# A change to a kernel

A Trainium2 kernel in raw Bass. Each change is traced through the code before it is run; then its result is given, and at the end why.

## The inputs

From the reference program:

~~~python
kernel_name = 'mk_xattn_ffn_d2_seqx_r8_3b5448'
~~~

The reference program's inputs, by name, type and shape:

~~~text
x: float32 [4, 256, 512]
ctx_4096: float32 [4, 1601, 512]
L0_xattn_Wq_d: float32 [512, 64]
L0_xattn_W_qk: float32 [64, 512]
L0_xattn_Wkv_d: float32 [512, 32]
L0_xattn_Wv_u: float32 [32, 512]
L0_ffn_weight_q: int32 [512, 512]
L0_ffn_scale: float32 [512, 4]
L0_ffn_zero_point: float32 [512, 4]
L0_ffn_bias: float32 [512]
L1_xattn_Wq: float32 [1536, 512]
L1_xattn_Wk: float32 [384, 512]
L1_xattn_Wv: float32 [384, 512]
L1_xattn_Wo: float32 [512, 1536]
L1_ffn_W: float32 [512, 512]
L1_ffn_b: float32 [512]
L1_ffn_A: float32 [512, 32]
L1_ffn_Bmat: float32 [32, 512]
L1_ffn_LiMEs: float32 [8, 32]
~~~

## The kernel

This version passes the check below. Parts that the changes do not touch are left out, as marked.

~~~python
from contextlib import ExitStack
import concourse.bass as bass
from concourse import mybir
F32 = mybir.dt.float32
F32R = mybir.dt.float32r
I32 = mybir.dt.int32
ALU = mybir.AluOpType
ACT = mybir.ActivationFunctionType
AX = mybir.AxisListType.X
ds = bass.ds
P = 128
BANK = 512
B, T, D = 4, 256, 512
# ... lines 14 to 19 left out
H1, KV1, HD1 = 16, 4, 96
S1 = float(HD1) ** -0.5
G = 4
NG = H0 // G
GC = G * T
QT = GC // P
# ... lines 26 to 68 left out
def shift_rows(dve, rows, turned, negid):
    return dve.tensor_tensor(rows.rearrange("p (j m) -> p j m", j=QT),
                             turned.rearrange("p (o m) -> p o m", o=1).broadcast_to([QT, QT, P]),
                             negid[:, :].rearrange("p (j o) -> p j o", o=1).broadcast_to([QT, QT, P]), ALU.mult)
def build(nc, A, out):
# ... lines 74 to 82 left out
    with ExitStack() as ctx:
# ... lines 84 to 86 left out
        negid = sb("negid", [QT, QT])
# ... lines 88 to 109 left out
def context_products(nc, A, ident, negid, ps, ln, wkvh, wkvl, wqh, wql, w0T, w1T, bias0, wqd, wqk, wvu, xa, cq,
# ... lines 111 to 120 left out
    with ExitStack() as ctx:
# ... lines 122 to 159 left out
        def groups(n):
# ... lines 161 to 167 left out
            order = [("k", n, 0), ("c", n - 1), ("k", n, 1), ("k", n, 2)]
            for t, g in enumerate(tiles):
                order += [g] + [("w", w) for w in ws[t:t + 1]]
            if n == N - 3:
                order += [("x", 0), ("x", 1)]
            if n == N - 2:
                order += [("cq",)]
            return order
# ... lines 176 to 189 left out
        order = list(at)
# ... lines 191 to 198 left out
        def transfers(n, per):
            return 16 * sum(per + (TILES[m % NP] == 4) for m in range(n % 2, n + 1, 2))
        def w_loads(w):
            return 16 * sum(1 for u in range(w % NW, w + 1, NW) if not F_0 <= u < F_1)
# ... lines 203 to 285 left out
        def _(pool):
# ... lines 287 to 296 left out
            ready.link(pool.affine_select(out=negid[:, :], in_=negid[:, :], compare_op=ALU.not_equal, fill=-1.0,
                                          base=0, pattern=[[-1, QT]], channel_multiplier=1))
        @block.tensor
        def _(pe):
            def open_bank(g):
                n = at[g][0]
                if n >= 4:
                    pe.wait_ge(*read(order[n - 4]))
                return bank_of(g)
            def turn(n):
# ... lines 307 to 309 left out
                pe.wait_ge(ctx_in[s], 16 * sum(1 + (TILES[m % NP] == 4) for m in range(s, n + 1, 3)))
# ... lines 311 to 399 left out
        def _(act):
# ... lines 401 to 418 left out
            def piece_hi(n):
# ... lines 420 to 422 left out
                for half in range(2):
                    act.wait_ge(tp, DC * n + 2 * half + 2)
                    src = ps[:, 2 * half * BANK:(2 * half + 2) * BANK].rearrange("p (c m) -> p c m", c=2)
                    act.copy(xh[:, n % 2, 2 * half:2 * half + 2, 0:k], src[:, :, 0:k]).then_inc(xh_done, 1)
            def weight(w):
                src = bank_of(("w", w)).rearrange("p (c m) -> p c m", c=DC)
                if w < F_0:
# ... lines 430 to 432 left out
                    act.copy(dst, src).then_inc(w_hi, 1)
                elif w < F_1:
                    act.wait_ge(*turned(("w", w)))
                    act.copy(w0T[:, :, (w - F_0) * P:(w - F_0 + 1) * P], src).then_inc(done["act"], 1)
                elif w >= F_O:
# ... lines 438 to 440 left out
                    act.copy(wo_out[:, w % 2, 0, :], bank_of(("w", w))[0:HD1, :]).then_inc(w_hi, 1)
            def keys_copy(n, j):
                if j % 2 == 0:
# ... lines 444 to 447 left out
                    act.copy(kst[:, k % 4, 0:SIZES[n % NP]], bank_of(g)[:, 0:SIZES[n % NP]]).then_inc(done["act"], 1)
            def values_copy(n, t):
                if t % 2:
# ... lines 451 to 455 left out
                    act.copy(vst[0:m, n % 2, :, t, :], bank_of(g)[0:m, HD0:WV].rearrange("p (k e) -> p k e", e=HD1))
                    act.copy(cn[0:m, n % 2, t, :].rearrange("p (r e) -> p r e", r=3),
                             bank_of(g)[0:m, 0:HD0].rearrange("p (o e) -> p o e", o=1).broadcast_to([m, 3, HD0]))\
                        .then_inc(done["act"], 1)
            def c_copy(n):
# ... lines 461 to 463 left out
                act.copy(cs[:, n % 2, 0:SIZES[n % NP]], bank_of(("c", n))[0:C0, 0:SIZES[n % NP]]).then_inc(c_hi, 1)
            for n in range(N + 1):
                for g in groups(n):
                    if g[0] == "w":
                        weight(g[1])
                        if g[1] == 0:
                            piece_hi(0)
                            act.wait_ge(w_d, 16)
                            act.copy(wkvh[:, :, WK:WK + HD0], wd[:, :, :]).then_inc(wd_hi, 1)
# ... lines 473 to 478 left out
                    elif g[0] == "x":
                        act.wait_ge(*turned(g))
                        act.copy(xaT[:, 2 * g[1]:2 * g[1] + 2, :], bank_of(g).rearrange("p (c m) -> p c m", c=2))\
                            .then_inc(done["act"], 1)
                    elif g[0] == "cq":
                        act.wait_ge(*turned(g))
                        act.copy(cq[:, :], bank_of(g)[0:LQ, 0:T]).then_inc(done["act"], 1)
# ... lines 486 to 572 left out
def latent_attention_and_ffn(nc, A, ident, negid, ps, ln, wkvh, wkvl, wqh, wql, w0T, bias0, wqd, wqk, wvu, xa, cq,
                             cst_scr, cv_scr, q_scr, k_scr, v_scr, x_scr):
    S = B * NG
# ... lines 576 to 579 left out
    NI = QT * len(cuts)
# ... lines 581 to 587 left out
    with ExitStack() as ctx:
# ... lines 589 to 598 left out
        cst = sb("cst", [HD1 + QT, 2, NC + 1], F32R)
        cv = sb("cv", [P, 2, KT, 64])
        ast = sb("ast", [HD1 + QT, H0 * T], F32R)
        pr = sb("pr", [P, NPR, GC])
        osb = sb("osb", [P, BANK])
        pm = sb("pm", [P, QT, len(cuts)])
        mx = sb("mx", [P, QT])
# ... lines 606 to 614 left out
        s_mm, exp_done, av_mm, o_done = sem("scores"), sem("probs"), sem("values"), sem("o_copied")
# ... lines 616 to 623 left out
        def maxima(s, first, end):
            return [("max", s, i) for i in range(first, end)] if s < S else []
        def beside(s):
# ... lines 627 to 646 left out
            main, ahead = [], maxima(s + 2, 0, LEAD)
            for i in range(LEAD, NI):
                main += extra.get(i, []) + maxima(s + 1, i, i + 1)
            if s + 1 == S:
                return main, [], tail
            return main, [("row", s + 1)] + ahead[:LEAD // 2], tail + ahead[LEAD // 2:]
        def before():
            out = [("a", 0, 0), ("a", 0, 1)] + maxima(0, 0, 2)
            for hp in range(2, 8):
                out += [("a", 0, hp)] + maxima(0, 5 * hp - 8, 5 * hp - 3)
            return out + [("row", 0)] + maxima(1, 0, LEAD)
        def after():
            e = B - 1
            return [("raise", S - 1), ("xt", e, 0, 0), ("xt", e, 0, 1), ("ffn", e, 0), ("ffn", e, 1),
# ... lines 661 to 685 left out
        def items():
            yield from before()
            for s in range(S):
# ... lines 689 to 694 left out
        at, order, count = {}, [], {"act": 0, "dve": 0}
        for g in items():
            count[last_reader(g)] += g[0] != "row"
            at[g] = (len(order), count[last_reader(g)])
            order.append(g)
# ... lines 700 to 760 left out
        def _(pool):
            ready = Chain(pool, const, 0)
            ready.link(pool.memset(cst[0:HD1, :, NC:NC + 1].bitcast(F32), 0.0))
            ready.link(pool.memset(cst[HD1:HD1 + QT, :, :].bitcast(F32), 1.0))
# ... lines 765 to 767 left out
        def _(pe):
            def scores(s, kt):
# ... lines 770 to 774 left out
                for half in range(2):
                    if 2 * n + half >= SB:
                        pe.wait_ge(exp_done, 2 * n + half - SB + 1)
                    mm = pe.matmul(bank((2 * n + half) % SB)[0:keys[kt], :],
                                   cst[0:HD1 + QT, b % 2, kt * P:kt * P + keys[kt]],
                                   ast[:, g * GC + half * BANK:g * GC + (half + 1) * BANK], start=True, stop=True)
                    mm.then_inc(s_mm, 1)
            def values(s, kt):
                n, b = s * KT + kt, s // NG
                if kt == 0 and s:
                    pe.wait_ge(o_done, s)
# ... lines 786 to 819 left out
            def ring_item(g):
                n, out = at[g][0], bank_of(g)
                if n >= RB:
                    pe.wait_ge(*read(order[n - RB]))
# ... lines 824 to 835 left out
                elif g[0] == "row":
                    pe.wait_ge(mxr_done, g[1] + 1)
                    mm = pe.transpose(out[0:QT, 0:P], mx[:, :], ident[:, :])
                elif g[0] == "raise":
                    pe.wait_ge(o_done, g[1] + 1)
# ... lines 841 to 874 left out
            for s in range(S):
# ... lines 876 to 885 left out
        def _(act):
# ... lines 887 to 894 left out
            def copy_o(s):
# ... lines 896 to 898 left out
                act.copy(osb[:, :], bank(OB)).then_inc(o_done, 1)
            def ring_item(g):
# ... lines 901 to 904 left out
                if g[0] == "xat":
                    act.copy(xaT[:, 2 * g[2]:2 * g[2] + 2, :], src.rearrange("p (c m) -> p c m", c=2)).then_inc(done["act"], 1)
                elif g[0] == "cq":
                    act.copy(cq[:, :], src[0:LQ, 0:T]).then_inc(done["act"], 1)
                elif g[0] == "a":
                    act.copy(ast[0:HD1, g[2] * BANK:(g[2] + 1) * BANK], src[0:HD1, :]).then_inc(ahi, 1)
                elif g[0] == "xt":
                    dst = (xth if g[2] else xT)[:, 2 * g[3]:2 * g[3] + 2, :]
                    act.copy(dst, src.rearrange("p (c m) -> p c m", c=2)).then_inc(xth_done if g[2] else done["act"], 1)
                else:
# ... lines 915 to 917 left out
                    if u < NQ:
                        act.copy(qst[:, u % 2, 0, :].bitcast(F32R), src).then_inc(qhi, 1)
                    elif u < NQ + NKL:
                        n = T if u == NQ + NKL - 1 else 2 * T
                        act.copy(qst[:, u % 2, 0, 0:n], src[:, 0:n]).then_inc(done["act"], 1)
                    else:
                        act.copy(latent_values()[:, :, u - NQ - NKL, :],
# ... lines 925 to 927 left out
            for s in range(S):
# ... lines 929 to 939 left out
        def _(dve):
# ... lines 941 to 974 left out
            def ring_item(g):
# ... lines 976 to 990 left out
                elif g[0] == "row":
                    grp = g[1] % NG
                    dve.wait_ge(*turned(g))
                    shift_rows(dve, ast[HD1:HD1 + QT, grp * GC:(grp + 1) * GC], src[0:QT, 0:P], negid).then_inc(row_done, 1)
# ... lines 995 to 1011 left out
                    else:
                        dve.wait_ge(xth_done, 2 * g[1] + g[3] + 1)
                        dve.tensor_tensor(xtl[:, cols, :], src.rearrange("p (c m) -> p c m", c=2), xth[:, cols, :],
                                          ALU.subtract).then_inc(done["dve"], 1)
                elif g[0] == "ffn":
                    _, e, t = g
                    xs = x[:, e % 2, t, :]
                    dve.wait_ge(*turned(g))
                    dve.tensor_tensor(xs, src, xs, ALU.add).then_inc(done["dve"], 1)
                    dve.wait_ge(*read(g))
                    chain.link(dve.tensor_tensor(xs, xs, bias0[:, :], ALU.add))
                    if t == TT - 1:
                        normalise(e, 1)
                else:
                    _, e, u = g
                    dve.wait_ge(qhi, NQ * e + u + 1)
                    dve.tensor_tensor(qst[:, u % 2, 1, :].bitcast(F32R), src, qst[:, u % 2, 0, :], ALU.subtract)\
                        .then_inc(done["dve"], 1)
            for g in to_read:
                ring_item(g)
def grouped_attention(nc, A, ident, negid, ps, ln, q_scr, k_scr, v_scr, x_scr, y_scr, z_scr, wo_scr, w1T, h8all, dlall):
    S = B * KV1
    KT = KT1
    keys = [P] * (KT - 1) + [NK - (KT - 1) * P]
    cuts = widths(NK, 4)
    NI = QT * len(cuts)
    KC = [(k0, n) for k0, n, _ in cuts]
    VC = [(0, 4), (4, 4), (8, 4), (12, 3)]
    K_AT, V_AT = 2, 7
    with ExitStack() as ctx:
        def sb(name, shape, dt=F32):
            return ctx.enter_context(nc.sbuf_tensor(name, shape, dt))
        def sem(name):
            return ctx.enter_context(nc.semaphore(name))
        kf = sb("kf", [HD1, NK])
        kh = sb("kh", [HD1 + QT, 3, NK + 1], F32R)
        kl = sb("kl", [HD1, 3, NK + 1], F32R)
        vf = sb("vf", [P, KT, HD1])
        vh = sb("vh", [P, 2, KT, HD1 + 1], F32R)
        vl = sb("vl", [P, 2, KT, HD1 + 1], F32R)
        qh = sb("qh", [HD1 + QT, 3, GC], F32R)
        ql = sb("ql", [HD1, 3, GC], F32R)
        woT = sb("woT", [HD1, 2, G, D], F32R)
        ph = sb("ph", [P, 2, GC], F32R)
        pl = sb("pl", [P, 2, GC], F32R)
        pf = sb("pf", [P, 2, BANK])
        xT = sb("xT1", [P, DC, T])
        x = sb("x1", [P, 2, TT, D])
        xn = sb("xn1", [P, TT, D])
        o = sb("o1", [P, GC])
        oh = sb("o1h", [HD1, GC], F32R)
        ol = sb("o1l", [HD1, GC], F32R)
        rec = sb("rec1", [P, G * TT])
        pm = sb("pm1", [P, QT, len(cuts)])
        mx = sb("mx1", [P, QT])
        aw = sb("aw", [P, DC, R])
        liT = sb("liT", [R, NE])
        bias8 = sb("bias8", [P, NE])
        zb = sb("zb", [R, T])
        sums = sb("sums", [QT, P])
        w_small, const = sem("w_small1"), sem("const1")
        k_in, v_in, q_in, x_in = sem("k_in"), sem("v_in"), [sem(f"q_in{i}") for i in range(3)], sem("x1_in")
        wo_in, sum_in = sem("wo_in"), sem("sum_in")
        kh_done, kl_done, vh_done, vl_done = sem("k_hi"), sem("k_lo"), sem("v_hi"), sem("v_lo")
        ring_mm, ring_done, mxr_done = sem("ring_product"), sem("ring_read"), sem("max_ready1")
        row_mm, row_done = sem("max_turned1"), sem("max_row1")
        s_mm, phi, exp_done, plo = sem("scores1"), sem("probs_hi"), sem("probs1"), sem("probs_lo")
        av_mm, o_done, n_done = sem("values1"), sem("o_copied1"), sem("x_normal")
        oh_done, ol_done = sem("o_hi"), sem("o_lo")
        y_st, z_st, step = sem("y_stored"), sem("z_stored"), sem("dve_step1")
        block = ctx.enter_context(nc.Block())
        OB, M0, RB, SB = 3, 5, 3, 3
        def bank(i, n=BANK):
            return ps[:, i * BANK:i * BANK + n]
        def beside(s):
            maxima = [("max", s + 1, i) for i in range(NI)] if s + 1 < S else []
            if s < 0:
                return [("max", 0, i) for i in range(NI)]
            if s == 0:
                return maxima
# ... lines 1092 to 1098 stand in the diff
            return order + maxima + ([("dl", e, 0)] if e >= 0 else [])
        def last_batch():
            e = B - 1
            return [("turn", e, 0), ("turn", e, 1), ("h", e, 0), ("h", e, 1), ("z", e, 0), ("h8", e, 0), ("dl", e, 0)]
# ... lines 1103 to 1109 stand in the diff
            return slice((s % 3) * (NK + 1), (s % 3) * (NK + 1) + NK)
        @block.sync
        def _(sp):
            def load_k(s):
                b, kv = divmod(s, KV1)
                if s:
                    sp.wait_ge(kl_done, 4 * s)
                sp.dma_start(kf[:, :], k_scr[b, kv * HD1:(kv + 1) * HD1, :]).then_inc(k_in, 16)
            def load_v(s):
                b, kv = divmod(s, KV1)
                if s:
                    sp.wait_ge(vl_done, 4 * s)
                else:
                    sp.wait_ge(const, 1)
                sp.dma_start(vf[:, 0:KT - 1, :], v_scr[b, kv, :, 0:KT - 1, :]).then_inc(v_in, 16)
                sp.dma_start(vf[0:keys[-1], KT - 1, :], v_scr[b, kv, 0:keys[-1], KT - 1, :]).then_inc(v_in, 16)
            def load_q(s):
                b, kv = divmod(s, KV1)
                if s >= 3:
                    sp.wait_ge(s_mm, (s - 2) * KT * 2)
                for part, q in ((0, qh), (1, ql)):
                    src = q_scr[b, part, kv * G * HD1:(kv + 1) * G * HD1, :].rearrange("(g d) t -> d g t", g=G)
                    sp.dma_start(q[0:HD1, s % 3, :].bitcast(F32).rearrange("d (g t) -> d g t", g=G), src)\
                        .then_inc(q_in[s % 3], 16)
            def load_wo(s):
                if s:
                    sp.wait_ge(ring_mm, ring["out", s - 1, TT * G - 1] + 1)
                sp.dma_start(woT[:, :, :, :].bitcast(F32), wo_scr[s % KV1].rearrange("r d h m -> d r h m")).then_inc(wo_in, 16)
            def load_x(b):
                if b >= 2:
                    sp.wait_ge(y_st, 16 * (b - 1))
                sp.dma_start(x[:, b % 2, :, :].rearrange("p a d -> p (a d)"), x_scr[b]).then_inc(x_in, 16)
            def store(e):
                sp.wait_ge(*read("z", e, 0))
                sp.dma_start(z_scr[e], zb[:, :]).then_inc(z_st, 16)
                sp.wait_ge(*read("h", e, 1))
                sp.dma_start(y_scr[e], x[:, e % 2, :, :].rearrange("p a d -> p (a d)")).then_inc(y_st, 16)
            load_k(0)
            load_q(0)
            load_v(0)
            load_k(1)
            load_q(1)
            load_wo(0)
            load_x(0)
            load_q(2)
            load_k(2)
            load_v(1)
            for s in range(S):
                if s + 3 < S:
                    load_k(s + 3)
                if 0 < s:
                    load_wo(s)
                if s + 2 < S:
                    load_v(s + 2)
                if s % KV1 == 1 and s > 1:
                    store((s - 1) // KV1 - 1)
                if s % KV1 == 2 and s // KV1 + 1 < B:
                    load_x(s // KV1 + 1)
                if s + 3 < S:
                    load_q(s + 3)
            store(B - 1)
            sp.wait_ge(y_st, B * 16)
            sp.wait_ge(z_st, B * 16)
        @block.gpsimd
        def _(pool):
            ready = Chain(pool, const, 0)
            ready.link(pool.memset(vf[:, KT - 1, :], 0.0))
            ready.link(pool.memset(vh[:, :, :, HD1:HD1 + 1].bitcast(F32), 1.0))
            ready.link(pool.memset(vl[:, :, :, HD1:HD1 + 1].bitcast(F32), 0.0))
            ready.link(pool.memset(kh[HD1:HD1 + QT, :, :].bitcast(F32), 1.0))
            ready.link(pool.memset(kh[0:HD1, :, NK:NK + 1].bitcast(F32), 0.0))
            for n in range(S * KT):
                m = keys[n % KT]
                for half in range(2):
                    cols = slice(half * BANK, (half + 1) * BANK)
                    pool.wait_ge(exp_done, 2 * n + half + 1)
                    pool.tensor_tensor(pl[0:m, n % 2, cols], pf[0:m, half, :], ph[0:m, n % 2, cols].bitcast(F32),
                                       ALU.subtract).then_inc(plo, 1)
        @block.tensor
        def _(pe):
            def ring_item(kind, a, i):
                n = ring[kind, a, i]
# ... lines 1192 to 1203 left out
                elif kind == "sum":
                    pe.wait_ge(sum_in, (a + 1) * 16)
                    mm = pe.matmul(at[:, 0:QT], sums[:, :], ident[0:QT, 0:QT], start=True, stop=True)
                elif kind == "out":
# ... lines 1208 to 1212 left out
                    pe.matmul(at, oh[:, cols], woT[:, 0, h, :], start=True, stop=False)
                    pe.matmul(at, oh[:, cols], woT[:, 1, h, :], start=False, stop=False)
# ... lines 1215 to 1237 left out
            def max_rows(s):
                pe.wait_ge(mxr_done, s + 1)
                pe.transpose(bank(M0)[0:QT, 0:P], mx[:, :], ident[:, :]).then_inc(row_mm, 1)
# ... lines 1241 to 1257 left out
            def values(s, kt, fill):
                n = s * KT + kt
                if kt == 0:
                    pe.wait_ge(vl_done, 4 * s + 4)
                    if s:
                        pe.wait_ge(o_done, 2 * s)
                m = keys[kt]
                for half in range(2):
                    out, cols = bank(OB + half)[0:HD1 + 1, :], slice(half * BANK, (half + 1) * BANK)
                    pe.wait_ge(phi, 2 * n + half + 1)
                    pe.matmul(out, vh[0:m, s % 2, kt, :], ph[0:m, n % 2, cols], start=(kt == 0), stop=False)
                    pe.matmul(out, vl[0:m, s % 2, kt, :], ph[0:m, n % 2, cols], start=False, stop=False)
                    pe.wait_ge(plo, 2 * n + half + 1)
                    mm = pe.matmul(out, vh[0:m, s % 2, kt, :], pl[0:m, n % 2, cols], start=False, stop=(kt == KT - 1))
                    if half == 0:
                        fill()
                mm.then_inc(av_mm, 1)
            pe.wait_ge(const, 5)
            for item in beside(-1):
                ring_item(*item)
            max_rows(0)
            pe.wait_ge(w_small, 48)
            for s in range(S):
                items = iter(beside(s))
                def fill():
                    item = next(items, None)
                    if item:
                        ring_item(*item)
                if s == 0:
                    scores(0, 0, lambda: None)
                for kt in range(KT):
                    if kt + 1 < KT:
                        scores(s, kt + 1, fill)
                        fill()
                    elif s + 1 < S:
                        scores(s + 1, 0, lambda: None)
                    if s + 1 < S and kt == KT - 2:
                        max_rows(s + 1)
                    late = kt > KT - 4
                    values(s, kt, (lambda: None) if late else fill)
                    if not late:
                        fill()
                assert next(items, None) is None
            for item in beside(S) + last_batch():
                ring_item(*item)
        @block.scalar
        def _(act):
            act.dma_start(aw[:, :, :], A["L1_ffn_A"].rearrange("(c p) r -> p c r", p=P)).then_inc(w_small, 16)
            with nc.allow_non_contiguous_dma(reason="256 values"):
                act.dma_start(liT[:, :], A["L1_ffn_LiMEs"].rearrange("e r -> r e")).then_inc(w_small, 16)
            act.dma_start(bias8[:, :], A["L1_ffn_b"][0:NE].rearrange("(a n) -> a n", a=1).to_broadcast([P, NE]))\
                .then_inc(w_small, 16)
            def keys_hi(s, i):
                k0, n = KC[i]
                if i == 0:
                    act.wait_ge(k_in, 16 * (s + 1))
                    if s >= 3:
                        act.wait_ge(s_mm, (s - 2) * KT * 2)
                act.copy(kh[0:HD1, s % 3, k0:k0 + n], kf[:, k0:k0 + n]).then_inc(kh_done, 1)
            def values_hi(s, i):
                t0, n = VC[i]
                if i == 0:
                    act.wait_ge(v_in, 32 * (s + 1))
                    act.wait_ge(const, 5)
                    if s >= 2:
                        act.wait_ge(av_mm, (s - 1) * KT)
                act.copy(vh[:, s % 2, t0:t0 + n, 0:HD1], vf[:, t0:t0 + n, :]).then_inc(vh_done, 1)
            for i in range(4):
                keys_hi(0, i)
            for i in range(4):
                values_hi(0, i)
            for i in range(4):
                keys_hi(1, i)
            def probs(s, kt):
                n = s * KT + kt
                if n >= 2:
                    act.wait_ge(av_mm, n - 1)
                for half in range(2):
                    src = bank((2 * n + half) % SB)[0:keys[kt], :]
                    cols = slice(half * BANK, (half + 1) * BANK)
                    act.wait_ge(s_mm, 2 * n + half + 1)
                    act.activation(ph[0:keys[kt], n % 2, cols], src, ACT.Exp, scale=S1).then_inc(phi, 1)
# ... lines 1340 to 1350 stand in the diff
                        values_hi(s + 1, kt - V_AT)
                if s + 1 < S:
                    probs(s + 1, 0)
                act.wait_ge(av_mm, (s + 1) * KT)
                if s:
# ... lines 1356 to 1364 stand in the diff
                k0, n = KC[i]
                dve.wait_ge(kh_done, 4 * s + i + 1)
                dve.tensor_tensor(kl[:, s % 3, k0:k0 + n], kf[:, k0:k0 + n], kh[0:HD1, s % 3, k0:k0 + n].bitcast(F32),
                                  ALU.subtract).then_inc(kl_done, 1)
            def values_lo(s, i):
                t0, n = VC[i]
                dve.wait_ge(vh_done, 4 * s + i + 1)
                dve.tensor_tensor(vl[:, s % 2, t0:t0 + n, 0:HD1], vf[:, t0:t0 + n, :],
                                  vh[:, s % 2, t0:t0 + n, 0:HD1].bitcast(F32), ALU.subtract).then_inc(vl_done, 1)
            def max_all(s):
                dve.wait_ge(*read("max", s, NI - 1))
                if s:
                    dve.wait_ge(row_mm, s)
                dve.reduce_max(mx[:, :], pm[:, :, :], AX).then_inc(mxr_done, 1)
            def rows_of(s):
                dve.wait_ge(row_mm, s + 1)
                if s < 3:
                    dve.wait_ge(const, 5)
                shift_rows(dve, qh[HD1:HD1 + QT, s % 3, :], bank(M0)[0:QT, 0:P], negid).then_inc(row_done, 1)
            def ring_item(kind, a, i):
                n = ring[kind, a, i]
                at = bank(M0 + n % RB)
                if kind == "sum":
                    dve.wait_ge(oh_done, a + 1)
                    dve.tensor_tensor(ol[:, :], o[0:HD1, :], oh[:, :].bitcast(F32), ALU.subtract).then_inc(ol_done, 1)
                if kind == "max" and i == 0 and a:
                    dve.wait_ge(mxr_done, a)
                if kind == "sum" and a:
                    dve.wait_ge(*read("out", a - 1, TT * G - 1))
                if kind == "out":
                    dve.wait_ge(*(read("out", a, i - TT) if i >= TT else read("sum", a, 0)))
                    if i == 0:
                        dve.wait_ge(x_in, 16 * (a // KV1 + 1))
                if kind == "z" and a:
                    dve.wait_ge(z_st, 16 * a)
                dve.wait_ge(ring_mm, n + 1)
                if kind == "max":
                    j, ch = i // len(cuts), i % len(cuts)
                    ins = dve.reduce_max(pm[:, j, ch:ch + 1], at[:, 0:cuts[ch][1]], AX)
                elif kind == "sum":
                    ins = dve.reciprocal(rec[:, :], at[:, 0:QT])
                elif kind == "out":
                    xs = x[:, (a // KV1) % 2, i % TT, :]
                    ins = dve.scalar_tensor_tensor(xs, at, rec[:, i:i + 1], xs, ALU.mult, ALU.add)
                elif kind == "turn":
                    ins = dve.tensor_copy(xT[:, 2 * i:2 * i + 2, :], at.rearrange("p (c m) -> p c m", c=2))
                elif kind == "h":
                    ins = dve.tensor_tensor(x[:, a % 2, i, :], at, x[:, a % 2, i, :], ALU.add)
                elif kind == "z":
                    ins = dve.tensor_copy(zb[:, :], at[0:R, 0:T])
                elif kind == "h8":
                    ins = dve.tensor_tensor(h8all[:, a, :], at[:, 0:NE], bias8[:, :], ALU.add)
                else:
                    ins = dve.tensor_copy(dlall[:, a, :], at[:, 0:NE])
                ins.then_inc(ring_done, 1)
            chain = Chain(dve, step, 0)
            def normalise(e, pause):
                dve.wait_ge(*read("out", KV1 * e + KV1 - 1, TT * G - 1))
                layernorm(dve, chain, xn, x[:, e % 2, :, :], ln["st"], ln["mv"], ln["v"], ln["t"], ln["u"],
                          ln["y"], pause).then_inc(n_done, 1)
            for i in range(4):
                keys_lo(0, i)
            first = iter(beside(-1))
            for i in range(4):
                for _ in range(4):
                    ring_item(*next(first))
                values_lo(0, i)
            for i in range(4):
                for _ in range(4):
                    ring_item(*next(first))
                keys_lo(1, i)
            max_all(0)
            rows_of(0)
            dve.wait_ge(w_small, 48)
            for s in range(S):
                items = iter(beside(s))
                def fill(n):
                    for _ in range(n):
                        item = next(items, None)
                        if item:
                            ring_item(*item)
                if s % KV1 == 1 and s > 1:
                    normalise((s - 1) // KV1 - 1, lambda: fill(2))
                for kt in range(KT):
# ... lines 1449 to 1451 left out
                    if s + 2 < S and K_AT <= kt < K_AT + 4:
                        keys_lo(s + 2, kt - K_AT)
                    if s + 1 < S and V_AT <= kt < V_AT + 4:
# ... lines 1455 to 1457 left out
                    if s + 1 < S and kt == KT - 3:
                        max_all(s + 1)
                        rows_of(s + 1)
            for item in beside(S):
                ring_item(*item)
            normalise(B - 1, lambda: None)
            for item in last_batch():
                ring_item(*item)
# ... lines 1466 to 1611 left out
~~~

## The check

Each version is built for the chip and then run in the instruction-level simulator with its race detector on. The run must end, and the outputs must be finite and agree with the reference within bounds. A version can fail by a data race, a semaphore race, a deadlock, NaN or inf, wrong values, a read of memory that it has not written, or a refusal by the build. The simulator fills memory that was never written with NaN and refuses most reads of bytes that still belong to an earlier tile.

## Change 1, to the kernel above

~~~diff
--- before.py
+++ after.py
@@ -1092,7 +1092,7 @@
             e = (s - 1) // KV1 - 1 if s % KV1 == 1 else -1
             later = [[], [], [], [("turn", e, 0), ("turn", e, 1)], [], [("h", e, 0)], [("h", e, 1)], [("z", e, 0), ("h8", e, 0)]] \
                 if e >= 0 else [[]] * (TT * G)
-            order, maxima = maxima[:8] + [("sum", s - 1, 0)], maxima[8:]
+            order, maxima = (maxima[:12] if s < S - 1 else [None] * 12 * (s < S)) + [("sum", s - 1, 0)], maxima[12:]
             for i in range(TT * G):
                 order += maxima[:2] + [("out", s - 1, i)] + later[i]
                 maxima = maxima[2:]
@@ -1103,7 +1103,8 @@
         ring = {}
         for s in range(-1, S + 1):
             for item in beside(s) + (last_batch() if s == S else []):
-                ring[item] = len(ring)
+                if item:
+                    ring[item] = len(ring)
         def read(kind, a, i):
             return ring_done, ring[kind, a, i] + 1
         def columns(s):
@@ -1340,11 +1341,17 @@
                     if 2 * n + half >= 2:
                         act.wait_ge(plo, 2 * n + half - 1)
                     act.activation(pf[0:keys[kt], half, :], src, ACT.Exp, scale=S1).then_inc(exp_done, 1)
+            def send_sums(s):
+                act.wait_ge(o_done, 2 * s + 2)
+                act.dma_start(sums[:, :], o[HD1:HD1 + 1, :].rearrange("o (j m) -> o j m", j=QT)).then_inc(sum_in, 16)
+                act.copy(oh[:, :], o[0:HD1, :]).then_inc(oh_done, 1)
             probs(0, 0)
             for s in range(S):
                 for kt in range(KT):
                     if kt:
                         probs(s, kt)
+                    if kt == 1 and s:
+                        send_sums(s - 1)
                     if s + 2 < S and K_AT <= kt < K_AT + 4:
                         keys_hi(s + 2, kt - K_AT)
                     if s + 1 < S and V_AT <= kt < V_AT + 4:
@@ -1356,9 +1363,7 @@
                     act.wait_ge(ring_mm, ring["out", s - 1, TT * G - 1] + 1)
                 for half in range(2):
                     act.copy(o[0:HD1 + 1, half * BANK:(half + 1) * BANK], bank(OB + half)[0:HD1 + 1, :]).then_inc(o_done, 1)
-                act.wait_ge(o_done, 2 * s + 2)
-                act.dma_start(sums[:, :], o[HD1:HD1 + 1, :].rearrange("o (j m) -> o j m", j=QT)).then_inc(sum_in, 16)
-                act.copy(oh[:, :], o[0:HD1, :]).then_inc(oh_done, 1)
+            send_sums(S - 1)
         @block.vector
         def _(dve):
             def keys_lo(s, i):
~~~

### Trace

1. Hunks in order.
   - `beside`: `maxima[:8]` becomes `maxima[:12]`, or 12 `None` entries at s = S-1. This moves ring items, and so banks 5 to 7.
   - `ring`: falsy items are not numbered.
   - ACT: `send_sums` holds the `o_done` wait, the `sums` DMA (`sum_in`) and the `oh` copy (`oh_done`). It is called at `kt == 1` of the next s.
   - ACT end of trip: those three lines go; `send_sums(S - 1)` follows the loop.

2. Sizes. `VC` ends at 12+3, so KT = 15. The vector prologue consumes 8×4 = 32 items, so NI = 32. TT*G = 8, S = 16.
   - s=1: 12 maxima, sum, 8 outs with 16 maxima, 4 maxima left: 41, as before (8+1+24+8).
   - s=5: plus 6 `later` items and `dl`: 48, as before.
   - s=15: 12 `None`, sum, 8 outs: 21.
   - s=16: `[None] * 12 * False` is empty, so sum comes first.

   Every max remains once, and both programs use the same list.

3. Do the `None` entries break an index or a call? Both `fill` functions test `if item`, and numbering skips them. Direct `ring_item(*item)` loops use s=-1 and s=16, where none exist. PE's `next(items, None) is None` could be fooled by a leftover `None`, but at s=15 the Nones lead. The passing version needs 48 fills at s=5, so the unchanged fills cover 21.

4. Does PE reach sum(s-1) before ACT can send it? The inside of `scores` is left out. Fills are 14(x+1)+24, where x is the number inside one `scores` call; 48 items require x at least 1. With x=1, kt=0 to 2 take four each, and the 13th item, sum, comes in scores(s,4) at kt=3. With x=2 it comes at kt=2. ACT's `send_sums(s-1)` needs `probs(s,1)`, hence scores(s,1), issued at PE kt=0. At s=15 the Nones give the same distance; without them sum would be the first fill, inside scores(15,1). This closes on `[None] * 12`.

5. Can ACT be stopped earlier? `probs(s,1)` waits `av_mm` n-1 = 15s, already passed at the end of the previous trip, and `plo`, which Pool raises after `exp_done`. PE's values(s,0) waits `o_done` 2s, which the retained copies raise. `send_sums(s-1)` waits `o_done` 2s, also already issued. No vector result newly blocks it.

6. The vector engine waits `oh_done` at sum, now its 13th item. ACT gets there after scores(s,1), which needs only the first few ring items, all maxima. Calls of `fill(2)` inside `normalise` may reach sum early; that wait is met without `n_done`. The turn items move from after index 20 to after index 24, farther from that danger. Vector fill counts are left out, but list totals are unchanged for s below 15.

7. Are moved reads of `o` overwritten? At the end of trip s ACT waits `ring["out", s - 1, TT * G - 1] + 1`. That product follows PE's sum wait `sum_in, (a + 1) * 16`, so the DMA has read `o`. The `ol` read of `o` was ordered before the out products by waits that are partly left out and that the diff does not touch.

8. Are `sums`, `oh` and `ol` overwritten early? `send_sums(s-1)` runs after the trip s-1 wait for out(s-2,7), so sum(s-2) and its eight products on PE have finished. `ol` is written after `oh_done`, inheriting that wait. The DMA source needs the ACT writes to have landed; `o_done` 2s+2 travels inside `send_sums`. The Trainium skill asks for such a completion wait even on one engine.

9. Semaphores: one `sums` DMA is in flight at a time, since the next follows ring_mm for the prior outs. `sum_in` therefore cannot be met by mixed increments.

10. Row transpose into bank 5: the ring tail is still max 31, then `dl` when present, and the total before `max_rows` is unchanged. `max_all` waits `read("max", s, NI - 1)`. The bank residues at the tail are thus as before.

11. SP: `load_wo(s)` waits for out(s-1,7), now index 36 of trip s, or 42 at s=5, still inside that trip. Its next loads are needed in trip s+1 or later. At the end, `send_sums(15)` serves beside(16).

12. Riskiest is the `sums`/`oh` send delayed past `probs(s,1)`. The 12 leading entries keep PE from meeting sum first, and the out(s-1,7) wait protects `o`. No fault follows from the printed lines; the forecast is a pass, with the hidden fill lines as the remaining risk.

Verdict before the run: it passes the check (chance of passing: 88 in 100).

### Result

The version passed the check. It also gave the right result on a Trainium2 chip.

## Why change 1 passed

A near version deadlocked:

~~~text
DeadlockException: Deadlock detected!
simulate(): machine quiescent with 30 timeline(s) still parked — deadlock:
  core 0 I-10848: parked on SemWait { wait: SyncWait { sync_type: semaphore, id: 176, ant_name: Some("ring_product"), wait_mode: sem_ge_imm, wait_value: Some(668), wait_reg: None }, receive_overhead_ns: 0 }
  core 0 I-11774: parked on SemWait { wait: SyncWait { sync_type: semaphore, id: 183, ant_name: Some("probs1"), wait_mode: sem_ge_imm, wait_value: Some(454), wait_reg: None }, receive_overhead_ns: 35 }
[cut]
~~~

From that version to this one:

~~~diff
--- before.py
+++ after.py
@@ -1093,5 +1093,5 @@
             later = [[], [], [], [("turn", e, 0), ("turn", e, 1)], [], [("h", e, 0)], [("h", e, 1)], [("z", e, 0), ("h8", e, 0)]] \
                 if e >= 0 else [[]] * (TT * G)
-            order, maxima = maxima[:12] + [("sum", s - 1, 0)], maxima[12:]
+            order, maxima = (maxima[:12] if s < S - 1 else [None] * 12 * (s < S)) + [("sum", s - 1, 0)], maxima[12:]
             for i in range(TT * G):
                 order += maxima[:2] + [("out", s - 1, i)] + later[i]
@@ -1104,5 +1104,6 @@
         for s in range(-1, S + 1):
             for item in beside(s) + (last_batch() if s == S else []):
-                ring[item] = len(ring)
+                if item:
+                    ring[item] = len(ring)
         def read(kind, a, i):
             return ring_done, ring[kind, a, i] + 1
~~~

The weak place is the last trip, s = 15 (S = 16, KT = 15). `maxima` is empty there, so in the near version `maxima[:12] + [("sum", s - 1, 0)]` makes the sum the first item. PE's first `fill` then waits `sum_in` for 15*16 = 240. ACT sends those sums only after both halves of `probs(15, 1)`, whose scores PE is still issuing.

The near run fits this. In Pool's `exp_done` wait, `2 * n + half + 1` = 454 gives n = 226 = 15*15 + 1, half 1: the second half of `probs(15, 1)` had not finished. So the stop likely lies between the halves of `scores(15, 1)`. The trips before s = 15 number 32 + 32 + 14*41 + 3*7 = 659 items, so the sum is 659 and out(14, 7) is 667; a `ring_product` wait for 668 is one for out(14, 7), likely SP's `load_wo(15)`. The message does not name the engines.

`[None] * 12 * (s < S)` restores the distance: the first twelve `fill` calls issue nothing, and the sum comes a few key tiles later. `if item:` keeps the ring numbers, and so banks and semaphore values, unshifted. The rule, from the code, is that an in-order PE queue must not wait for sums that need its own later scores.

The trace in hindsight. Step 4 decided it: "without them sum would be the first fill, inside scores(15,1)" is what the near run shows. Step 11 is false in "or 42 at s=5": only four `later` items (two turns, two h) precede out 7, as z and h8 follow it, so the index is 40. Its "index 36 of trip s" also fails at s = 15, where out 7 is index 20, counting the Nones. The conclusion there stands.

Steps 4 and 6 rested on the left-out body of `scores` and the left-out vector fill counts. The pass settles both for the simulator; the message makes a fill between the score halves likely. The separate chip run gave the right result.

To carry over. When a send is moved later and its consumer is delayed by filler work items, check the trip where the filler list is empty: count the calls before the consumer there, and confirm that placeholders do not alter the item numbers.
